# Setup phase of the fused AdaLN and quantised FFN kernel: more warm-up matmuls, w1 rounding moved earlier on ScalarE, w1 transposes split into two halves on TensorE

A Trainium2 kernel in raw Bass, reviewed for correctness before it was run.

## The reference

~~~python
import numpy as np
import jax
import jax.numpy as jnp
def _softmax(x, axis=-1):
    return jax.nn.softmax(x, axis=axis)
def _gelu(x):
    return jax.nn.gelu(x, approximate=True)
def _silu(x):
    return jax.nn.silu(x)
def _sigmoid(x):
    return jax.nn.sigmoid(x)
def _layernorm(x, axis=-1, eps=1e-05):
    m = jnp.mean(x, axis=axis, keepdims=True)
    v = jnp.var(x, axis=axis, keepdims=True)
    return (x - m) / jnp.sqrt(v + eps)
def _scatter_add(tgt, idx, src, axis=0):
    return tgt.at[idx].add(src)
def _segment_sum(src, seg, n):
    return jax.ops.segment_sum(src, seg, n)
kernel_name = 'mk_adaln_ffn_d1_seqx_r4_e36ea9'
def setup_inputs(seed: int=0):
    np.random.seed(seed)
    _w = jnp.asarray
    def _rec_inputs():
        import jax
        import jax.numpy as jnp
        _rk = jax.random.key(seed)
        x = -0.000125 + 0.9999 * jax.random.normal(jax.random.fold_in(_rk, 1), (2, 1024, 256), jnp.float32)
        _lenS = 1024 - jax.random.randint(jax.random.fold_in(_rk, 7), (2,), 0, max(1, 1024 // 4) + 1, jnp.int32)
        _lenS2 = 1024 - jax.random.randint(jax.random.fold_in(_rk, 8), (2,), 0, max(1, 1024 // 4) + 1, jnp.int32)
        cond_512 = 0.00782532 + 1.00527 * jax.random.normal(jax.random.fold_in(_rk, 11), (2, 128), jnp.float32)
        return (x, cond_512)
    x, cond_512 = _rec_inputs()
    def _L0_cond_setup():
        import jax, jax.numpy as jnp
        import numpy as np
        IN_DIM = 256
        OUT_DIM = 256
        MU_DIM = 128
        K = 30
        key = jax.random.key(seed)
        k1, k2, k3, k4, k5 = jax.random.split(key, 5)
        B, S = (16, 512)
        x = jax.random.normal(k1, (B, S, IN_DIM), dtype=jnp.float32)
        mu = jax.random.normal(k2, (B, MU_DIM), dtype=jnp.float32)
        W_dec = jax.random.normal(k3, (MU_DIM, (IN_DIM + 1) * K), dtype=jnp.float32) / np.sqrt(MU_DIM)
        b_dec = jax.random.normal(k4, ((IN_DIM + 1) * K,), dtype=jnp.float32) * 0.01
        V = jax.random.normal(k5, (K, OUT_DIM), dtype=jnp.float32) / np.sqrt(K)
        return {'x': x, 'mu': mu, 'W_dec': W_dec, 'b_dec': b_dec, 'V': V}
    _L0_cond_all = _L0_cond_setup()
    _L0_cond_in = {k: v for k, v in _L0_cond_all.items() if k in ('W_dec', 'b_dec', 'V')}
    del _L0_cond_all
    def _L0_ffn_setup():
        import jax, jax.numpy as jnp
        import numpy as np
        EMBED_DIM = 256
        HIDDEN = 4 * EMBED_DIM
        BATCH, SEQ = (4, 1024)
        EPS = 1e-05
        def _quant_weight(w):
            s = jnp.clip(jnp.mean(jnp.abs(w)), EPS, None)
            wq = jnp.clip(jnp.round(w / s), -1.0, 1.0) * s
            return w + jax.lax.stop_gradient(wq - w)
        def _quant_act(x):
            scale = 127.0 / jnp.clip(jnp.max(jnp.abs(x), axis=-1, keepdims=True), EPS, None)
            xq = jnp.clip(jnp.round(x * scale), -128.0, 127.0) / scale
            return x + jax.lax.stop_gradient(xq - x)
        def _bitlinear(x, w):
            return jnp.einsum('bsi,oi->bso', _quant_act(x), _quant_weight(w))
        key = jax.random.key(seed)
        k1, k2, k3 = jax.random.split(key, 3)
        x = jax.random.normal(k1, (BATCH, SEQ, EMBED_DIM), dtype=jnp.float32)
        w1 = jax.random.normal(k2, (HIDDEN, EMBED_DIM), dtype=jnp.float32) * (1.0 / np.sqrt(EMBED_DIM))
        w2 = jax.random.normal(k3, (EMBED_DIM, HIDDEN), dtype=jnp.float32) * (1.0 / np.sqrt(HIDDEN))
        return {'x': x, 'w1': w1, 'w2': w2}
    _L0_ffn_all = _L0_ffn_setup()
    _L0_ffn_in = {k: v for k, v in _L0_ffn_all.items() if k in ('w1', 'w2')}
    del _L0_ffn_all
    return {'x': x, 'cond_512': cond_512, 'L0_cond_W_dec': _L0_cond_in['W_dec'], 'L0_cond_b_dec': _L0_cond_in['b_dec'], 'L0_cond_V': _L0_cond_in['V'], 'L0_ffn_w1': _L0_ffn_in['w1'], 'L0_ffn_w2': _L0_ffn_in['w2']}
def reference(x, cond_512, L0_cond_W_dec, L0_cond_b_dec, L0_cond_V, L0_ffn_w1, L0_ffn_w2):
    import jax
    import jax.numpy as jnp
    def _L0_cond_ref(x, mu, W_dec, b_dec, V):
        import jax, jax.numpy as jnp
        import numpy as np
        IN_DIM = 256
        OUT_DIM = 256
        MU_DIM = 128
        K = 30
        B = mu.shape[0]
        U = (mu @ W_dec + b_dec).reshape(B, IN_DIM + 1, K)
        param = jnp.einsum('bik,kj->bij', U, V)
        weight = param[:, :-1, :]
        bias = param[:, -1, :]
        out = jnp.einsum('bsd,bde->bse', x, weight)
        out = out + bias[:, None, :]
        return out
    def _L0_ffn_ref(x, w1, w2):
        import jax, jax.numpy as jnp
        import numpy as np
        EMBED_DIM = 256
        HIDDEN = 4 * EMBED_DIM
        BATCH, SEQ = (4, 1024)
        EPS = 1e-05
        def _quant_weight(w):
            s = jnp.clip(jnp.mean(jnp.abs(w)), EPS, None)
            wq = jnp.clip(jnp.round(w / s), -1.0, 1.0) * s
            return w + jax.lax.stop_gradient(wq - w)
        def _quant_act(x):
            scale = 127.0 / jnp.clip(jnp.max(jnp.abs(x), axis=-1, keepdims=True), EPS, None)
            xq = jnp.clip(jnp.round(x * scale), -128.0, 127.0) / scale
            return x + jax.lax.stop_gradient(xq - x)
        def _bitlinear(x, w):
            return jnp.einsum('bsi,oi->bso', _quant_act(x), _quant_weight(w))
        h = jax.nn.gelu(_bitlinear(x, w1), approximate=False)
        return _bitlinear(h, w2)
    x = x + _L0_ffn_ref(_L0_cond_ref(x, cond_512, L0_cond_W_dec, L0_cond_b_dec, L0_cond_V), L0_ffn_w1, L0_ffn_w2)
    return x
_drawn_inputs = setup_inputs
def setup_inputs(seed=0):
    import zlib
    import numpy as np
    out = dict(_drawn_inputs(seed))
    spreads = {}
    factors = {'L0_cond_b_dec': 3.871}
    for name, (base, spread) in spreads.items():
        noise = np.random.default_rng([zlib.crc32(name.encode()), seed]).standard_normal(out[name].shape)
        drawn = base * np.exp(spread * noise) if base else spread * noise
        out[name] = jnp.asarray(drawn.astype(out[name].dtype))
    for name, factor in factors.items():
        out[name] = (out[name] * factor).astype(out[name].dtype)
    return out
~~~

## The kernel before

This version passed the check below.

~~~python
import concourse.bass as bass
from concourse import mybir
from contextlib import ExitStack
FP32 = mybir.dt.float32
BF16 = mybir.dt.bfloat16
I16 = mybir.dt.int16
ALU = mybir.AluOpType
ACT = mybir.ActivationFunctionType
AXX = mybir.AxisListType.X
P = 128
OFFSET = 16384.0
MAGIC = 1.5 * 2 ** 23 + OFFSET
EPS = 1e-5
QMAX = 127.0
def adaln_ffn(nc, x, cond, w_dec, b_dec, v_dec, w1, w2, out):
    B, S, D = x.shape
    MU = cond.shape[1]
    K = v_dec.shape[0]
    H = w1.shape[0]
    TPB = S // P
    NT = B * TPB
    DC = D // P
    HC = H // P
    HALF = H // 2
    assert B == 2 and MU == P and D == 2 * P and H == 8 * P
    FIRST_PAIR, END_PAIR = 1, TPB - 3
    GI = 16
    GN = GI * K
    QUADS = 4
    NQ = D // (GI * QUADS)
    GROUPS = NQ * QUADS
    GPL = 2
    LOADS = GROUPS // GPL
    LOADS_FIRST = 4
    WARM = (8, 2, 2, 2)
    x_v = x.rearrange("b (p t) c -> p b t c", t=TPB)
    out_v = out.rearrange("b (p t) c -> p b t c", t=TPB)
    ctx = ExitStack()
    with ctx:
        def sb(name, shape, dt=FP32):
            return ctx.enter_context(nc.sbuf_tensor(name, shape, dt))
        def pb(name, shape, dt=FP32):
            return ctx.enter_context(nc.psum_tensor(name, shape, dt))
        def sem(name):
            return ctx.enter_context(nc.semaphore(name))
        x_sb = sb("x_sb", [P, B, TPB, D])
        w_dec_sb = sb("w_dec_sb", [P, D * K])
        w_dec_last = sb("w_dec_last", [P, K])
        mu_t = sb("mu_t", [P, B])
        mu_rep = sb("mu_rep", [P, 32 // B, B])
        b_row = sb("b_row", [P, NQ, GN])
        u_row = sb("u_row", [P, NQ, GN])
        warm = sb("warm", [P, 1])
        warm_h = sb("warm_h", [P, 512], BF16)
        b_dec_last = sb("b_dec_last", [K, 1])
        v_sb = sb("v_sb", [K, D])
        w1_sb = sb("w1_sb", [P, HC, D])
        w2_sb = sb("w2_sb", [P, DC, H])
        w1_q = sb("w1_q", [P, HC, D])
        w2_q = sb("w2_q", [P, DC, H])
        ident = sb("ident", [P, P])
        ident_h = sb("ident_h", [P, P], BF16)
        ones = sb("ones", [P, P])
        pick = sb("pick", [P, B, QUADS])
        w1_t = sb("w1_t", [P, DC, H], BF16)
        w2_t = sb("w2_t", [P, HC, D], BF16)
        u_t = sb("u_t", [K, DC, B, P])
        u_last = sb("u_last", [K, B, P])
        w_ada = sb("w_ada", [P, B, DC, D])
        bias_all = sb("bias_all", [P, B, D])
        w1_sum = sb("w1_sum", [P, 2])
        w2_sum = sb("w2_sum", [P, 2])
        w_abs = sb("w_abs", [P, H])
        s1 = sb("s1", [P, 3])
        s2 = sb("s2", [P, 3])
        x_cur = [sb(f"x_cur{k}", [P, D]) for k in range(2)]
        x_t = [sb(f"x_t{k}", [P, DC, P]) for k in range(2)]
        y_sb = [sb(f"y_sb{k}", [P, D]) for k in range(2)]
        y_q = [sb(f"y_q{k}", [P, D]) for k in range(2)]
        yq_t = [sb(f"yq_t{k}", [P, DC, P], BF16) for k in range(2)]
        h_sb = [sb(f"h_sb{k}", [P, H]) for k in range(2)]
        h_q = [sb(f"h_q{k}", [P, H]) for k in range(2)]
        hq_t = [sb(f"hq_t{k}", [P, HC, P], BF16) for k in range(2)]
        o_sb = [sb(f"o_sb{k}", [P, D]) for k in range(2)]
        y_st = [sb(f"y_st{k}", [P, 4]) for k in range(2)]
        h_st = [sb(f"h_st{k}", [P, 4]) for k in range(2)]
        ps_h = [pb(f"ps_h{k}", [P, 2, 512]) for k in range(2)]
        ps_x = pb("ps_x", [P, 512])
        ps_y = pb("ps_y", [P, 512])
        ps_t = pb("ps_t", [P, 512])
        ps_o = pb("ps_o", [P, 512])
        ps_xt = ps_x[:, 0:D].rearrange("p (c q) -> p c q", c=DC)
        ps_yqt = ps_x[:, D:D + D // 2].bitcast(BF16).rearrange("p (c q) -> p c q", c=DC)
        ps_hqt = ps_t[:, :].bitcast(BF16).rearrange("p (c q) -> p c q", c=HC)
        def low_half(t):
            return t.bitcast(BF16).rearrange("p (n two) -> p n two", two=2)[:, :, 0]
        w1_low = low_half(w1_q[:, :, :].rearrange("p t c -> p (t c)")).rearrange("p (t c) -> p t c", t=HC)
        w2_low = low_half(w2_q[:, :, :].rearrange("p a h -> p (a h)")).rearrange("p (a q t) -> p a t q", a=DC, t=HC)
        yq_low = [low_half(y_q[k][:, :]) for k in range(2)]
        hq_low = [low_half(h_q[k][:, :]) for k in range(2)]
        ps_u = [ps_x, ps_y, ps_t, ps_o]
        ps_sum = [ps_h[1][:, 0, 0:1], ps_t[:, 0:1]]
        ps_sel = [bank[0:K, 0:B * P].rearrange("k (b i) -> k b i", b=B) for bank in (ps_x, ps_y)]
        ps_w1t = ps_h[1]
        ps_w2t = [ps_o, ps_t]
        ps_ulast = ps_h[0][0:K, 0, 0:B * P].rearrange("k (b q) -> k b q", b=B)
        ps_bias = ps_h[0][:, 0, :].rearrange("p (b c) -> p b c", b=B)
        ps_w_a0 = ps_h[0][:, 0, :].rearrange("p (b c) -> p b c", b=B)
        ps_w_a1 = [ps_h[0][:, 1, 0:D], ps_h[0][:, 0, 0:D]]
        ps_warm = ps_h[0][:, 1, :]
        s_w1 = [sem(f"w1_loaded{n}") for n in range(2)]
        s_mu = sem("mu_loaded")
        s_brow0 = sem("b_row_zeroed")
        s_brow = sem("b_row_loaded")
        s_small = sem("small_loaded")
        s_wdec = [sem(f"w_dec_loaded{n}") for n in range(LOADS)]
        s_murep = sem("mu_rep_ready")
        s_urow = sem("u_row_copied")
        s_warm = sem("warm_zeroed")
        s_warmh = sem("warm_h_zeroed")
        s_x = [sem(f"x_loaded{n}") for n in range(2)]
        s_w2 = [sem(f"w2_loaded{a}") for a in range(DC)]
        s_ident0 = sem("ident_zeroed")
        s_ident = sem("ident_ready")
        s_identh = sem("ident_bf16_ready")
        s_ones = sem("ones_ready")
        s_wsum = sem("weight_magnitudes_summed")
        s_wtot = sem("weight_magnitudes_totalled")
        s_dve = sem("vector_setup_step")
        s_w1clip = sem("w1_clipped")
        s_s1 = sem("w1_scale_ready")
        s_s2 = sem("w2_scale_ready")
        s_w1q = sem("w1_quantised")
        s_w1t = sem("w1_transposed")
        s_w1c = sem("w1_t_copied")
        s_w2q = sem("w2_quantised")
        s_w2t = sem("w2_transposed")
        s_w2c = sem("w2_t_copied")
        s_u = sem("u_product")
        s_utc = sem("u_t_copied")
        s_sel = sem("u_selected")
        s_wada = sem("w_ada_product")
        s_wadac = sem("w_ada_copied")
        s_w2clip = sem("w2_clipped")
        s_ulast = sem("u_bias_row_product")
        s_ulastc = sem("u_bias_row_ready")
        s_pick0 = sem("pick_zeroed")
        s_pick = sem("pick_ready")
        s_bias = sem("bias_product")
        s_biasc = sem("bias_copied")
        x_cur_ready = sem("x_cur_ready")
        xt_done = sem("xt_done")
        xt_copied = sem("xt_copied")
        y_done = sem("y_done")
        y_sum = sem("y_sum")
        y_max = sem("y_max")
        y_inv = sem("y_inv")
        y_rcp = sem("y_rcp")
        c1_ready = sem("c1_ready")
        yq_ready = sem("yq_ready")
        yqt_done = sem("yqt_done")
        yqt_copied = sem("yqt_copied")
        mm1_done = sem("mm1_done")
        gelu_done = sem("gelu_done")
        h_max = sem("h_max")
        h_inv = sem("h_inv")
        h_rcp = sem("h_rcp")
        c2_ready = sem("c2_ready")
        hq_ready = sem("hq_ready")
        hqt_done = sem("hqt_done")
        hqt_copied = sem("hqt_copied")
        mm2_done = sem("mm2_done")
        out_ready = sem("out_ready")
        store_done = [sem(f"store_done{k}") for k in range(2)]
        def in_loop(j):
            return not isinstance(j, int)
        def live(j):
            return in_loop(j) or 0 <= j < NT
        def x_tile(i, k):
            return x_sb[:, k, i, :] if isinstance(i, int) else x_sb[:, k, bass.ds(i, 1), :].rearrange("p t c -> p (t c)")
        block = ctx.enter_context(nc.Block())
        @block.sync
        def _(sp):
            def load_wdec(n):
                cols = slice(n * GPL * GN, (n + 1) * GPL * GN)
                sp.dma_start(w_dec_sb[:, cols], w_dec[:, cols]).then_inc(s_wdec[n], 16)
            w1_v = w1.rearrange("(p t) c -> p t c", t=HC)
            w2_v = w2.rearrange("(a p) h -> p a h", a=DC)
            with nc.allow_non_contiguous_dma(reason="a few hundred elements"):
                sp.dma_start(mu_t[:, :], cond.rearrange("b m -> m b")).then_inc(s_mu, 16)
                load_wdec(0)
                sp.dma_start(b_dec_last[:, :], b_dec[D * K:].rearrange("(k o) -> k o", o=1)).then_inc(s_small, 16)
                sp.dma_start(w_dec_last[:, :], w_dec[:, D * K:]).then_inc(s_small, 16)
            load_wdec(1)
            sp.dma_start(v_sb[:, :], v_dec).then_inc(s_small, 16)
            sp.wait_ge(s_brow0, 1)
            for b in range(B):
                sp.dma_start(b_row[b:P:32, :, :], b_dec[0:D * K].rearrange("(q g n) -> g q n", g=QUADS, n=GN)).then_inc(s_brow, 16)
            for n in range(2, LOADS_FIRST):
                load_wdec(n)
            for n in range(2):
                half = slice(n * HC // 2, (n + 1) * HC // 2)
                sp.dma_start(w1_sb[:, half, :], w1_v[:, half, :]).then_inc(s_w1[n], 16)
            for n in range(LOADS_FIRST, LOADS):
                load_wdec(n)
            sp.dma_start(x_sb[:, :, 0:2, :], x_v[:, :, 0:2, :]).then_inc(s_x[0], 16)
            for a in range(DC):
                sp.dma_start(w2_sb[:, a, :], w2_v[:, a, :]).then_inc(s_w2[a], 16)
            sp.dma_start(x_sb[:, :, 2:, :], x_v[:, :, 2:, :]).then_inc(s_x[1], 16)
            def store(j, i, k):
                sp.wait_ge(out_ready, j + 1)
                sp.dma_start(out_v[:, k, bass.ds(i, 1), :], o_sb[k][:, :].unsqueeze(1)).then_inc(store_done[k], 16)
            with sp.Fori(0, TPB) as i:
                for k in range(B):
                    store(2 * i + k, i, k)
            for k in range(B):
                sp.wait_ge(store_done[k], 16 * TPB)
        @block.gpsimd
        def _(pool):
            pool.memset(warm_h[:, :], 0.0).then_inc(s_warmh, 1)
            pool.memset(warm[:, :], 0.0).then_inc(s_warm, 1)
            pool.memset(ident[:, :], 0.0).then_inc(s_ident0, 1)
            pool.memset(ones[:, :], 1.0).then_inc(s_ones, 1)
            pool.wait_ge(s_ident0, 1)
            pool.affine_select(out=ident[:, :], in_=ident[:, :], compare_op=ALU.not_equal, fill=1.0, base=0,
                               pattern=[[-1, P]], channel_multiplier=1).then_inc(s_ident, 1)
            pool.wait_ge(s_ident, 1)
            pool.tensor_copy(ident_h[:, :], ident[:, :]).then_inc(s_identh, 1)
            pool.memset(pick[:, :, :], 0.0).then_inc(s_pick0, 1)
            pool.wait_ge(s_pick0, 1)
            pool.affine_select(out=pick[:, :, :], in_=pick[:, :, :], compare_op=ALU.not_equal, fill=1.0,
                               base=0, pattern=[[-1, B], [-32, QUADS]], channel_multiplier=1).then_inc(s_pick, 1)
            def take_x(n, i, k):
                if in_loop(n) or n >= 6:
                    pool.wait_ge(xt_done, n - 1)
                pool.tensor_copy(x_cur[k][:, :], x_tile(i, k)).then_inc(x_cur_ready, 1)
            def scale_y(n, k):
                pool.wait_ge(y_inv, n + 1)
                if in_loop(n) or n >= 2:
                    pool.wait_ge(gelu_done, n - 1)
                pool.tensor_tensor(y_st[k][:, 3:4], y_st[k][:, 1:2], s1[:, 0:1], ALU.mult).then_inc(c1_ready, 1)
            def scale_h(n, k):
                pool.wait_ge(h_inv, n + 1)
                if in_loop(n) or n >= 2:
                    pool.wait_ge(out_ready, n - 1)
                pool.tensor_tensor(h_st[k][:, 3:4], h_st[k][:, 1:2], s2[:, 0:1], ALU.mult).then_inc(c2_ready, 1)
            def slot(j, i, k):
                if live(j - 1):
                    scale_h(j - 1, 1 - k)
                if live(j + 5):
                    take_x(j + 5, i + 2 + k, 1 - k)
                if live(j + 2):
                    scale_y(j + 2, k)
            pool.wait_ge(s_s1, 1)
            scale_y(0, 0)
            scale_y(1, 1)
            pool.wait_ge(s_x[1], 16)
            take_x(4, 2, 0)
            pool.wait_ge(s_s2, 1)
            slot(0, 0, 0)
            slot(1, 0, 1)
            with pool.Fori(FIRST_PAIR, END_PAIR) as i:
                for k in range(2):
                    slot(2 * i + k, i, k)
            for j in range(2 * END_PAIR, NT + 2):
                slot(j, j // 2, j % 2)
        @block.tensor
        def _(pe):
            def transpose_low(dst, src):
                return nc.tensor.transpose(dst, src, ident_h[:, :])
            def transpose_w1():
                for half in range(2):
                    pe.wait_ge(s_w1q, half + 1)
                    for a in range(DC):
                        bank = ps_w1t[:, a, :].bitcast(BF16).rearrange("p (t q) -> p t q", t=HC)
                        for t in range(half * HC // 2, (half + 1) * HC // 2):
                            last = transpose_low(bank[:, t, :], w1_low[:, t, a * P:(a + 1) * P])
                        if half == 1:
                            last.then_inc(s_w1t, 1)
            def transpose_w2():
                pe.wait_ge(s_w2q, 2)
                for r in range(2):
                    bank = ps_w2t[r][:, :].bitcast(BF16).rearrange("p (t a q) -> p t a q", t=HC // 2, a=DC)
                    for t in range(HC // 2):
                        for a in range(DC):
                            last = transpose_low(bank[:, t, a, :], w2_low[:, a, r * (HC // 2) + t, :])
                    last.then_inc(s_w2t, 1)
            def total(part, dst):
                for n in range(2):
                    last = nc.tensor.matmul(dst, ones[:, :], part[:, n:n + 1], start=(n == 0), stop=(n == 1))
                last.then_inc(s_wtot, 1)
            def transpose_x(n, k):
                if not in_loop(n) and n < 4:
                    pe.wait_ge(s_x[0], 16)
                    src = x_tile(n // 2, k)
                else:
                    pe.wait_ge(x_cur_ready, n - 3)
                    src = x_cur[k][:, :]
                if not in_loop(n) and n == 0:
                    pe.wait_ge(s_utc, 1)
                else:
                    pe.wait_ge(xt_copied, n)
                if in_loop(n) or n >= 4:
                    pe.wait_ge(yqt_copied, n - 2)
                for c in range(DC):
                    last = nc.tensor.transpose(ps_xt[:, c, :], src[:, c * P:(c + 1) * P], ident[:, :])
                last.then_inc(xt_done, 1)
            def transpose_yq(n, k):
                pe.wait_ge(yq_ready, n + 1)
                if in_loop(n) or n >= 1:
                    pe.wait_ge(yqt_copied, n)
                for c in range(DC):
                    last = transpose_low(ps_yqt[:, c, :], yq_low[k][:, c * P:(c + 1) * P])
                last.then_inc(yqt_done, 1)
            def product_y(n, k):
                pe.wait_ge(xt_copied, n + 1)
                if not in_loop(n) and n < B:
                    pe.wait_ge(s_wadac, n + 2)
                if in_loop(n) or n >= 1:
                    pe.wait_ge(y_sum, n)
                for c in range(DC):
                    last = nc.tensor.matmul(ps_y[:, 0:D], x_t[k][:, c, :], w_ada[:, k, c, :],
                                            start=(c == 0), stop=(c == DC - 1))
                last.then_inc(y_done, 1)
            def product_1(n, k):
                pe.wait_ge(yqt_copied, n + 1)
                if not in_loop(n) and n == 0:
                    pe.wait_ge(s_w1c, 2)
                if in_loop(n) or n >= 2:
                    pe.wait_ge(gelu_done, n - 1)
                for half in range(2):
                    for c in range(DC):
                        last = nc.tensor.matmul(ps_h[k][:, half, :], yq_t[k][:, c, :],
                                                w1_t[:, c, half * HALF:(half + 1) * HALF],
                                                start=(c == 0), stop=(c == DC - 1))
                last.then_inc(mm1_done, 1)
            def transpose_hq(n, k):
                pe.wait_ge(hq_ready, n + 1)
                if in_loop(n) or n >= 1:
                    pe.wait_ge(hqt_copied, n)
                for t in range(HC):
                    last = transpose_low(ps_hqt[:, t, :], hq_low[k][:, t * P:(t + 1) * P])
                last.then_inc(hqt_done, 1)
            def product_2(n, k):
                pe.wait_ge(hqt_copied, n + 1)
                if in_loop(n) or n >= 1:
                    pe.wait_ge(out_ready, n)
                for t in range(HC):
                    last = nc.tensor.matmul(ps_o[:, 0:D], hq_t[k][:, t, :], w2_t[:, t, :],
                                            start=(t == 0), stop=(t == HC - 1))
                last.then_inc(mm2_done, 1)
            def slot(j, k):
                if live(j):
                    product_1(j, k)
                if live(j + 3):
                    product_y(j + 3, 1 - k)
                if live(j - 1):
                    transpose_hq(j - 1, 1 - k)
                if live(j - 2):
                    product_2(j - 2, k)
                if live(j + 2):
                    transpose_yq(j + 2, k)
                if live(j + 4):
                    transpose_x(j + 4, k)
            def keep_warm(n):
                for _ in range(n):
                    nc.tensor.matmul(ps_warm, warm_h[:, 0:P], warm_h[:, :], start=True, stop=True)
            def product_u(q):
                for g in range(QUADS):
                    n = q * QUADS + g
                    if n % GPL == 0:
                        pe.wait_ge(s_wdec[n // GPL], 16)
                    last = nc.tensor.matmul(ps_u[q][32 * g:32 * g + 32, 0:GN], mu_rep[:, :, :].rearrange("p r b -> p (r b)"),
                                            w_dec_sb[:, n * GN:(n + 1) * GN], start=True, stop=True)
                last.then_inc(s_u, 1)
            def select_u(q):
                a, i0 = q // 2, (q % 2) * (P // 2)
                pe.wait_ge(s_pick, 1)
                pe.wait_ge(s_urow, max(q, a) + 1)
                for i in range(GI):
                    last = nc.tensor.matmul(ps_sel[a][:, :, i0 + i:i0 + P // 2:GI], u_row[:, q, i * K:(i + 1) * K],
                                            pick[:, :, :], start=True, stop=True)
                if q % 2 == 1:
                    last.then_inc(s_sel, 1)
            def product_ulast():
                pe.wait_ge(s_small, 48)
                nc.tensor.matmul(ps_ulast, w_dec_last[:, :], mu_t[:, :].unsqueeze(2).broadcast_to([P, B, P]),
                                 start=True, stop=True).then_inc(s_ulast, 1)
            def decode_bias():
                pe.wait_ge(s_ulastc, 1)
                for b in range(B):
                    last = nc.tensor.matmul(ps_bias[:, b, :], u_last[:, b, :], v_sb[:, :], start=True, stop=True)
                last.then_inc(s_bias, 1)
            def decode(a, b):
                pe.wait_ge(s_utc, a + 1)
                if (a, b) == (0, 0):
                    pe.wait_ge(s_biasc, 1)
                if (a, b) == (1, 1):
                    pe.wait_ge(s_wadac, 1)
                dst = ps_w_a0[:, b, :] if a == 0 else ps_w_a1[b]
                last = nc.tensor.matmul(dst, u_t[:, a, b, :], v_sb[:, :], start=True, stop=True)
                if a == 1 or b == B - 1:
                    last.then_inc(s_wada, 1)
            pe.wait_ge(s_warmh, 1)
            keep_warm(WARM[0])
            pe.wait_ge(s_mu, 16)
            pe.wait_ge(s_murep, 1)
            product_u(0)
            product_ulast()
            keep_warm(WARM[1])
            product_u(1)
            decode_bias()
            select_u(0)
            keep_warm(WARM[2])
            pe.wait_ge(s_ones, 1)
            pe.wait_ge(s_wsum, 2)
            total(w1_sum, ps_sum[0])
            product_u(2)
            select_u(1)
            decode(0, 0)
            decode(0, 1)
            keep_warm(WARM[3])
            product_u(3)
            select_u(2)
            select_u(3)
            transpose_w1()
            decode(1, 0)
            decode(1, 1)
            transpose_x(0, 0)
            transpose_x(1, 1)
            keep_warm(0)
            product_y(0, 0)
            transpose_x(2, 0)
            product_y(1, 1)
            transpose_x(3, 1)
            transpose_yq(0, 0)
            product_y(2, 0)
            transpose_yq(1, 1)
            pe.wait_ge(s_wsum, 4)
            total(w2_sum, ps_sum[1])
            slot(0, 0)
            transpose_w2()
            pe.wait_ge(s_w2c, 2)
            slot(1, 1)
            with pe.Fori(FIRST_PAIR, END_PAIR) as i:
                for k in range(2):
                    slot(2 * i + k, k)
            for j in range(2 * END_PAIR, NT + 2):
                slot(j, j % 2)
        @block.scalar
        def _(act):
            def copy_q(dst, src):
                return nc.scalar.activation(dst, src.bitcast(I16), ACT.Copy, bias=-OFFSET)
            def copy_xt(n, k, bank_written=None):
                act.wait_ge(xt_done, n + 1)
                if in_loop(n) or n >= 2:
                    act.wait_ge(y_done, n - 1)
                nc.scalar.copy(x_t[k][:, :, :], ps_xt).then_inc(xt_copied, 1)
            def copy_yqt(n, k):
                act.wait_ge(yqt_done, n + 1)
                if in_loop(n) or n >= 2:
                    act.wait_ge(mm1_done, n - 1)
                copy_q(yq_t[k][:, :, :], ps_yqt).then_inc(yqt_copied, 1)
            def quantise_y(n, k):
                act.wait_ge(y_rcp, n + 1)
                if in_loop(n) or n >= 2:
                    act.wait_ge(yqt_done, n - 1)
                nc.scalar.activation(y_q[k][:, :], y_sb[k][:, :], ACT.Copy, bias=MAGIC,
                                     scale=y_st[k][:, 2:3]).then_inc(yq_ready, 1)
            def magnitudes(w_half, part):
                nc.scalar.activation(w_abs[:, :], w_half, ACT.Abs, accum_out=part).then_inc(s_wsum, 1)
            def gelu(n, k):
                act.wait_ge(mm1_done, n + 1)
                act.wait_ge(c1_ready, n + 1)
                if in_loop(n) or n >= 2:
                    act.wait_ge(hq_ready, n - 1)
                nc.scalar.activation(h_sb[k][:, :], ps_h[k][:, :, :].rearrange("p a n -> p (a n)"), ACT.Gelu,
                                     scale=y_st[k][:, 3:4]).then_inc(gelu_done, 1)
            def copy_hqt(n, k):
                act.wait_ge(hqt_done, n + 1)
                if in_loop(n) or n >= 2:
                    act.wait_ge(mm2_done, n - 1)
                copy_q(hq_t[k][:, :, :], ps_hqt).then_inc(hqt_copied, 1)
            def slot(j, k):
                if live(j):
                    gelu(j, k)
                if live(j + 2):
                    quantise_y(j + 2, k)
                if live(j - 1):
                    copy_hqt(j - 1, 1 - k)
                if live(j + 4):
                    act.wait_ge(xt_done, j + 5)
                if live(j + 2):
                    copy_yqt(j + 2, k)
                if live(j + 4):
                    copy_xt(j + 4, k)
            act.wait_ge(s_warm, 1)
            nc.scalar.activation(warm[:, :], warm[:, :], ACT.Gelu)
            def copy_w1t(a):
                act.wait_ge(s_w1t, a + 1)
                copy_q(w1_t[:, a, :], ps_w1t[:, a, :].bitcast(BF16)).then_inc(s_w1c, 1)
            def round_w1(n):
                half = slice(n * HC // 2, (n + 1) * HC // 2)
                act.wait_ge(s_w1clip, n + 1)
                act.wait_ge(s_s1, 2)
                nc.scalar.activation(w1_q[:, half, :], w1_q[:, half, :], ACT.Copy, bias=MAGIC,
                                     scale=s1[:, 2:3]).then_inc(s_w1q, 1)
            def round_w2(a):
                act.wait_ge(s_w2clip, a + 1)
                act.wait_ge(s_s2, 2)
                nc.scalar.activation(w2_q[:, a, :], w2_q[:, a, :], ACT.Copy, bias=MAGIC,
                                     scale=s2[:, 2:3]).then_inc(s_w2q, 1)
            def copy_w2t(r):
                act.wait_ge(s_w2t, r + 1)
                copy_q(w2_t[:, r * (HC // 2):(r + 1) * (HC // 2), :], ps_w2t[r][:, :].bitcast(BF16)).then_inc(s_w2c, 1)
            act.wait_ge(s_bias, 1)
            nc.scalar.copy(bias_all[:, :, :], ps_bias).then_inc(s_biasc, 1)
            act.wait_ge(s_w1[1], 16)
            magnitudes(w1_sb[:, HC // 2:, :].rearrange("p t c -> p (t c)"), w1_sum[:, 1:2])
            act.wait_ge(s_sel, 1)
            nc.scalar.copy(u_t[:, 0, :, :], ps_sel[0]).then_inc(s_utc, 1)
            act.wait_ge(s_wada, 1)
            nc.scalar.copy(w_ada[:, :, 0, :], ps_w_a0).then_inc(s_wadac, 1)
            round_w1(0)
            round_w1(1)
            copy_w1t(0)
            copy_w1t(1)
            copy_xt(0, 0)
            copy_xt(1, 1)
            copy_xt(2, 0)
            quantise_y(0, 0)
            act.wait_ge(xt_done, 4)
            act.wait_ge(yqt_done, 1)
            copy_xt(3, 1)
            copy_yqt(0, 0)
            quantise_y(1, 1)
            copy_yqt(1, 1)
            act.wait_ge(s_w2[1], 16)
            magnitudes(w2_sb[:, 1, :], w2_sum[:, 1:2])
            slot(0, 0)
            round_w2(0)
            round_w2(1)
            copy_w2t(0)
            copy_w2t(1)
            slot(1, 1)
            with act.Fori(FIRST_PAIR, END_PAIR) as i:
                for k in range(2):
                    slot(2 * i + k, k)
            for j in range(2 * END_PAIR, NT + 2):
                slot(j, j % 2)
        @block.vector
        def _(dve):
            steps = [0]
            def step(ins):
                steps[0] += 1
                ins.then_inc(s_dve, 1)
                dve.wait_ge(s_dve, steps[0])
            def magnitudes(w_half, part):
                nc.vector.tensor_reduce(part, w_half, AXX, ALU.add, apply_absolute_value=True).then_inc(s_wsum, 1)
            def weight_scales(s, n, ready):
                dve.wait_ge(s_wtot, n)
                step(nc.vector.tensor_scalar(s[:, 0:1], ps_sum[n - 1], 1.0 / (H * D), EPS, ALU.mult, ALU.max))
                nc.vector.tensor_scalar(s[:, 1:2], s[:, 0:1], -1.0, None, ALU.mult).then_inc(ready, 1)
                nc.vector.reciprocal(s[:, 2:3], s[:, 0:1]).then_inc(ready, 1)
            def add_bias(n, k):
                dve.wait_ge(y_done, n + 1)
                if in_loop(n) or n >= 2:
                    dve.wait_ge(yq_ready, n - 1)
                nc.vector.tensor_tensor(y_sb[k][:, :], ps_y[:, 0:D], bias_all[:, k, :], ALU.add).then_inc(y_sum, 1)
            def y_maximum(n, k):
                dve.wait_ge(y_sum, n + 1)
                nc.vector.tensor_reduce(y_st[k][:, 0:1], y_sb[k][:, :], AXX, ALU.max,
                                        apply_absolute_value=True).then_inc(y_max, 1)
            def y_inverse(n, k):
                dve.wait_ge(y_max, n + 1)
                if in_loop(n) or n >= 2:
                    dve.wait_ge(c1_ready, n - 1)
                nc.vector.tensor_scalar(y_st[k][:, 1:2], y_st[k][:, 0:1], EPS, 1.0 / QMAX,
                                        ALU.max, ALU.mult).then_inc(y_inv, 1)
            def y_scale(n, k):
                dve.wait_ge(y_inv, n + 1)
                nc.vector.reciprocal(y_st[k][:, 2:3], y_st[k][:, 1:2]).then_inc(y_rcp, 1)
            def h_maximum(n, k):
                dve.wait_ge(gelu_done, n + 1)
                nc.vector.tensor_reduce(h_st[k][:, 0:1], h_sb[k][:, :], AXX, ALU.max,
                                        apply_absolute_value=True).then_inc(h_max, 1)
            def h_inverse(n, k):
                dve.wait_ge(h_max, n + 1)
                if in_loop(n) or n >= 2:
                    dve.wait_ge(c2_ready, n - 1)
                nc.vector.tensor_scalar(h_st[k][:, 1:2], h_st[k][:, 0:1], EPS, 1.0 / QMAX,
                                        ALU.max, ALU.mult).then_inc(h_inv, 1)
            def h_scale(n, k):
                dve.wait_ge(h_inv, n + 1)
                nc.vector.reciprocal(h_st[k][:, 2:3], h_st[k][:, 1:2]).then_inc(h_rcp, 1)
            def quantise_h(n, k):
                dve.wait_ge(h_rcp, n + 1)
                if in_loop(n) or n >= 2:
                    dve.wait_ge(hqt_done, n - 1)
                nc.vector.tensor_scalar(h_q[k][:, :], h_sb[k][:, :], h_st[k][:, 2:3], MAGIC,
                                        ALU.mult, ALU.add).then_inc(hq_ready, 1)
            def output(n, i, k):
                dve.wait_ge(mm2_done, n + 1)
                dve.wait_ge(c2_ready, n + 1)
                if in_loop(i) or i >= 1:
                    dve.wait_ge(store_done[k], 16 * i)
                nc.vector.scalar_tensor_tensor(o_sb[k][:, :], ps_o[:, 0:D], h_st[k][:, 3:4], x_tile(i, k),
                                               ALU.mult, ALU.add).then_inc(out_ready, 1)
            def slot(j, i, k):
                if live(j):
                    h_maximum(j, k)
                if live(j + 3):
                    add_bias(j + 3, 1 - k)
                if live(j):
                    h_inverse(j, k)
                if live(j + 3):
                    y_maximum(j + 3, 1 - k)
                if live(j):
                    h_scale(j, k)
                if live(j + 3):
                    y_inverse(j + 3, 1 - k)
                if live(j):
                    quantise_h(j, k)
                if live(j + 3):
                    y_scale(j + 3, 1 - k)
                if live(j - 2):
                    output(j - 2, i - 1, k)
            def add_b_dec(q):
                dve.wait_ge(s_u, q + 1)
                nc.vector.tensor_tensor(u_row[:, q, :], ps_u[q][:, 0:GN], b_row[:, q, :], ALU.add).then_inc(s_urow, 1)
            def clip_w1(n):
                half = slice(n * HC // 2, (n + 1) * HC // 2)
                nc.vector.tensor_scalar(w1_q[:, half, :], w1_sb[:, half, :], s1[:, 1:2], s1[:, 0:1],
                                        ALU.max, ALU.min).then_inc(s_w1clip, 1)
            nc.vector.memset(b_row[:, :, :], 0.0).then_inc(s_brow0, 1)
            dve.wait_ge(s_mu, 16)
            nc.vector.tensor_copy(mu_rep[:, :, :], mu_t[:, :].unsqueeze(1).broadcast_to([P, 32 // B, B])).then_inc(s_murep, 1)
            dve.wait_ge(s_ulast, 1)
            nc.vector.tensor_scalar(u_last[:, :, :], ps_ulast, b_dec_last[:, 0:1], None, ALU.add).then_inc(s_ulastc, 1)
            dve.wait_ge(s_brow, 16 * B)
            add_b_dec(0)
            add_b_dec(1)
            dve.wait_ge(s_w1[0], 16)
            magnitudes(w1_sb[:, 0:HC // 2, :].rearrange("p t c -> p (t c)"), w1_sum[:, 0:1])
            weight_scales(s1, 1, s_s1)
            dve.wait_ge(s_s1, 2)
            clip_w1(0)
            clip_w1(1)
            add_b_dec(2)
            add_b_dec(3)
            dve.wait_ge(s_sel, 2)
            nc.vector.tensor_copy(u_t[:, 1, :, :], ps_sel[1]).then_inc(s_utc, 1)
            for b in range(B):
                dve.wait_ge(s_wada, b + 2)
                nc.vector.tensor_copy(w_ada[:, b, 1, :], ps_w_a1[b]).then_inc(s_wadac, 1)
            def first_y(n, k):
                dve.wait_ge(s_biasc, 1)
                add_bias(n, k)
                y_maximum(n, k)
                y_inverse(n, k)
                y_scale(n, k)
            def clip_w2(a):
                nc.vector.tensor_scalar(w2_q[:, a, :], w2_sb[:, a, :], s2[:, 1:2], s2[:, 0:1],
                                        ALU.max, ALU.min).then_inc(s_w2clip, 1)
            first_y(0, 0)
            first_y(1, 1)
            dve.wait_ge(s_w2[0], 16)
            magnitudes(w2_sb[:, 0, :], w2_sum[:, 0:1])
            first_y(2, 0)
            weight_scales(s2, 2, s_s2)
            dve.wait_ge(s_s2, 2)
            clip_w2(0)
            clip_w2(1)
            slot(0, 0, 0)
            slot(1, 0, 1)
            with dve.Fori(FIRST_PAIR, END_PAIR) as i:
                for k in range(2):
                    slot(2 * i + k, i, k)
            for j in range(2 * END_PAIR, NT + 2):
                slot(j, j // 2, j % 2)
_INS = ['x', 'cond_512', 'L0_cond_W_dec', 'L0_cond_b_dec', 'L0_cond_V', 'L0_ffn_w1', 'L0_ffn_w2']
_OUT = (2, 1024, 256)
def kernel(**inputs):
    import numpy as _np
    import concourse.bacc as _bacc
    from concourse import mybir as _mybir
    from concourse.bass_utils import run_bass_kernel_spmd as _run
    nc = _bacc.Bacc("TRN2", target_bir_lowering=False, num_devices=1)
    arrays, args = {}, []
    for name in _INS:
        a = _np.ascontiguousarray(inputs[name])
        arrays[f"in_{name}_dram"] = a
        args.append(nc.dram_tensor(f"in_{name}_dram", a.shape, _mybir.dt.from_np(a.dtype), kind="ExternalInput").ap())
    args.append(nc.dram_tensor("out_dram", _OUT, FP32, kind="ExternalOutput").ap())
    adaln_ffn(nc, *args)
    r = _run(nc, [arrays], core_ids=[0])
    return r.results[0]["out_dram"]
~~~

## The change

The change shortens the setup before the main loop and keeps the PE clock from dropping back. More `keep_warm` matmuls on a zeroed tile fill the places where TensorE waits for loads or for other engines. ScalarE rounds both halves of w1 as soon as they are clipped, before it copies the decoded `u_t` and `w_ada`. TensorE can then transpose the first half of w1 ahead of `select_u(2)` and `select_u(3)`, and the second half after them.

~~~diff
--- before.py
+++ after.py
@@ -31,9 +31,9 @@
     GROUPS = NQ * QUADS
     GPL = 2
     LOADS = GROUPS // GPL
     LOADS_FIRST = 4
-    WARM = (8, 2, 2, 2)
+    WARM = (8, 4, 4, 10, 2, 4, 3, 4)
     x_v = x.rearrange("b (p t) c -> p b t c", t=TPB)
     out_v = out.rearrange("b (p t) c -> p b t c", t=TPB)
     ctx = ExitStack()
     with ctx:
@@ -267,17 +267,16 @@
         @block.tensor
         def _(pe):
             def transpose_low(dst, src):
                 return nc.tensor.transpose(dst, src, ident_h[:, :])
-            def transpose_w1():
-                for half in range(2):
-                    pe.wait_ge(s_w1q, half + 1)
-                    for a in range(DC):
-                        bank = ps_w1t[:, a, :].bitcast(BF16).rearrange("p (t q) -> p t q", t=HC)
-                        for t in range(half * HC // 2, (half + 1) * HC // 2):
-                            last = transpose_low(bank[:, t, :], w1_low[:, t, a * P:(a + 1) * P])
-                        if half == 1:
-                            last.then_inc(s_w1t, 1)
+            def transpose_w1(half):
+                pe.wait_ge(s_w1q, half + 1)
+                for a in range(DC):
+                    bank = ps_w1t[:, a, :].bitcast(BF16).rearrange("p (t q) -> p t q", t=HC)
+                    for t in range(half * HC // 2, (half + 1) * HC // 2):
+                        last = transpose_low(bank[:, t, :], w1_low[:, t, a * P:(a + 1) * P])
+                    if half == 1:
+                        last.then_inc(s_w1t, 1)
             def transpose_w2():
                 pe.wait_ge(s_w2q, 2)
                 for r in range(2):
                     bank = ps_w2t[r][:, :].bitcast(BF16).rearrange("p (t a q) -> p t a q", t=HC // 2, a=DC)
@@ -409,27 +408,31 @@
             product_ulast()
             keep_warm(WARM[1])
             product_u(1)
             decode_bias()
+            keep_warm(WARM[2])
             select_u(0)
-            keep_warm(WARM[2])
+            keep_warm(WARM[3])
             pe.wait_ge(s_ones, 1)
             pe.wait_ge(s_wsum, 2)
             total(w1_sum, ps_sum[0])
+            keep_warm(WARM[4])
             product_u(2)
+            keep_warm(WARM[5])
             select_u(1)
+            keep_warm(WARM[6])
             decode(0, 0)
             decode(0, 1)
-            keep_warm(WARM[3])
+            keep_warm(WARM[7])
             product_u(3)
+            transpose_w1(0)
             select_u(2)
             select_u(3)
-            transpose_w1()
+            transpose_w1(1)
             decode(1, 0)
             decode(1, 1)
             transpose_x(0, 0)
             transpose_x(1, 1)
-            keep_warm(0)
             product_y(0, 0)
             transpose_x(2, 0)
             product_y(1, 1)
             transpose_x(3, 1)
@@ -516,14 +519,14 @@
             act.wait_ge(s_bias, 1)
             nc.scalar.copy(bias_all[:, :, :], ps_bias).then_inc(s_biasc, 1)
             act.wait_ge(s_w1[1], 16)
             magnitudes(w1_sb[:, HC // 2:, :].rearrange("p t c -> p (t c)"), w1_sum[:, 1:2])
+            round_w1(0)
+            round_w1(1)
             act.wait_ge(s_sel, 1)
             nc.scalar.copy(u_t[:, 0, :, :], ps_sel[0]).then_inc(s_utc, 1)
             act.wait_ge(s_wada, 1)
             nc.scalar.copy(w_ada[:, :, 0, :], ps_w_a0).then_inc(s_wadac, 1)
-            round_w1(0)
-            round_w1(1)
             copy_w1t(0)
             copy_w1t(1)
             copy_xt(0, 0)
             copy_xt(1, 1)
~~~

## The check

The check is the build for the chip, then a run in the instruction-level simulator with its race detector on. The run must end, and the outputs must be finite and agree with the reference within bounds. The ways it can end:

A. it passes
B. a data race: two accesses to the same memory (SBUF, PSUM or DRAM) that nothing orders, a PSUM bank conflict among them
C. a semaphore race: a wait that different increments can meet, or an increment or clear that is not ordered with a wait and can change what the wait sees
D. deadlock or hang: instructions wait on each other for ever, whether the build finds the cycle, the simulator stops, or the run times out
E. NaN or inf turns up in an output or on the way
F. wrong values: finite, but they differ from the reference by more than the check allows
G. a read of memory that was never written or still holds another tile's data, or an access out of bounds
H. the build refuses the kernel: no space, an operand or instruction that the hardware rules do not allow, or a check of the builder such as low-precision accumulation
I. the chip stops the program with an error

## The review, before the run

**Warm-up matmuls.** `ps_warm = ps_h[0][:, 1, :]` is bank 1 of `ps_h[0]`. Its only other setup user is `ps_w_a1[0]`, written by `decode(1, 0)` after the last `keep_warm`. Nobody reads the bank before that, and all its writers are on PE. ScalarE's reads of `ps_bias` and `ps_w_a0` are in bank 0. `warm_h` is covered by `s_warmh`. The tuple has eight entries and indices 0 to 7 are used. Safe.

**Split transposes.** `transpose_w1(0)` writes both banks of `ps_h[1]`, and bank 0 held `ps_sum[0]`. Its wait `s_w1q >= 1` follows `round_w1(0)`, which waits for `s_s1 >= 2`, so VectorE has already read the sum. `select_u(2)` and `select_u(3)` write `ps_y`, another bank. `s_w1t` is still incremented once per bank, in half 1 only. The bf16 transposes do not accumulate. Safe.

**Early rounding, deadlock.** `round_w1` needs `s_w1clip` and `s_s1`, hence `s_wtot >= 1`, hence `total(w1_sum, ...)`. PE reaches that through `s_urow >= 1`, `s_ulastc` and `s_wsum >= 2`. ScalarE's share of `s_wsum` is issued before the rounding. `decode(0, 0)` then waits for `s_utc`, which ScalarE gives after both roundings. VectorE's clips come before `add_b_dec(2)`. There is no cycle.

**s_utc and s_wsum.** Both have increments from ScalarE and VectorE. VectorE's `s_utc` increment needs `s_sel >= 2`, which PE issues after its own wait for `s_utc >= 1`, so that wait has one possible source. `s_wsum >= 2` needs both first increments, and the second pair comes after `s_wtot`. Safe.

**s_wadac, the least trusted place.** It takes one increment from ScalarE (`w_ada[:, :, 0, :]`, reading `ps_w_a0`) and two from VectorE (`w_ada[:, b, 1, :]`). `decode(1, 1)` runs `pe.wait_ge(s_wadac, 1)` and then overwrites bank 0 of `ps_h[0]`, which ScalarE's copy reads. The wait must therefore mean ScalarE's increment.

In the old order ScalarE issued that copy before `round_w1(0)`. PE waited for `s_w1q` in `transpose_w1` before `decode(1, 0)`, so ScalarE's increment preceded `decode(1, 0)`. VectorE's first increment waits for `s_wada >= 2`, which `decode(1, 0)` gives, so it always came second.

In the new order `s_w1q` reaches 2 before ScalarE starts the `u_t` copy, so it says nothing about the `w_ada` copy. After `decode(0, 1)` raises `s_wada` to 1, PE waits, apart from `s_pick`, already met, only for:
- `s_wdec`;
- `s_w1q`, already met;
- `s_urow` 3 and 4, from VectorE;
- `s_utc >= 2`, completed by VectorE after `s_sel >= 2`.

None of these depends on ScalarE's `w_ada` copy. `decode(1, 0)` can raise `s_wada` to 2 and VectorE can raise `s_wadac` from 0 to 1 while ScalarE has not finished. The wait `s_wadac >= 1` can then be met by either engine's increment, and the two are unordered. If VectorE's comes first, `decode(1, 1)` overwrites bank 0 under ScalarE's read.

In likely timing ScalarE wins easily: one 512-column copy against four warm-ups, four fp32 products, many transposes and the selections. The values would then be right, but a detector that reasons by order can still object. The wait precedes the conflicting write, so the semaphore finding should come before a data race on the bank.

**Later waits on s_wadac.** `product_y(0, 0)` first waits for `xt_copied >= 1`, which ScalarE gives after its `w_ada` copy, so its wait for 2 is sound. `product_y(1, 1)` waits for 3, all the increments.

**Data layout.** The unordered writes to `w_ada` by ScalarE and VectorE interleave in bytes but are disjoint. The split `x_sb` loads have the same pattern and passed before.

**Numerics.** The magic-number rounding, scales, shapes and dtypes are unchanged. No uninitialised read is added.

Chances: A 16%, B 11%, C 68%, D 1%, E 0.5%, F 1%, G 1%, H 1%, I 0.5%.

Forecast: C

## The result

The version failed with a semaphore race.

~~~text
SemaphoreRace: DVE (I-1080) increments semaphore 142:w_ada_copied from 1 to 2 and is not ordered after PE (I-404)'s wait for it >= 1, which can be met by Activation (I-850) (incremented it to 1) and also by this update: on hardware the wait may pass after either.
~~~

## The repair

A later version passed the same check. Against the failing version:

~~~diff
--- before.py
+++ after.py
@@ -140,7 +140,7 @@
         s_utc = sem("u_t_copied")
         s_sel = sem("u_selected")
         s_wada = sem("w_ada_product")
-        s_wadac = sem("w_ada_copied")
+        s_wadac = [sem(f"w_ada_copied{a}") for a in range(DC)]
         s_w2clip = sem("w2_clipped")
         s_ulast = sem("u_bias_row_product")
         s_ulastc = sem("u_bias_row_ready")
@@ -314,7 +314,8 @@
             def product_y(n, k):
                 pe.wait_ge(xt_copied, n + 1)
                 if not in_loop(n) and n < B:
-                    pe.wait_ge(s_wadac, n + 2)
+                    pe.wait_ge(s_wadac[0], 1)
+                    pe.wait_ge(s_wadac[1], n + 1)
                 if in_loop(n) or n >= 1:
                     pe.wait_ge(y_sum, n)
                 for c in range(DC):
@@ -395,7 +396,7 @@
                 if (a, b) == (0, 0):
                     pe.wait_ge(s_biasc, 1)
                 if (a, b) == (1, 1):
-                    pe.wait_ge(s_wadac, 1)
+                    pe.wait_ge(s_wadac[0], 1)
                 dst = ps_w_a0[:, b, :] if a == 0 else ps_w_a1[b]
                 last = nc.tensor.matmul(dst, u_t[:, a, b, :], v_sb[:, :], start=True, stop=True)
                 if a == 1 or b == B - 1:
@@ -525,7 +526,7 @@
             act.wait_ge(s_sel, 1)
             nc.scalar.copy(u_t[:, 0, :, :], ps_sel[0]).then_inc(s_utc, 1)
             act.wait_ge(s_wada, 1)
-            nc.scalar.copy(w_ada[:, :, 0, :], ps_w_a0).then_inc(s_wadac, 1)
+            nc.scalar.copy(w_ada[:, :, 0, :], ps_w_a0).then_inc(s_wadac[0], 1)
             copy_w1t(0)
             copy_w1t(1)
             copy_xt(0, 0)
@@ -655,7 +656,7 @@
             nc.vector.tensor_copy(u_t[:, 1, :, :], ps_sel[1]).then_inc(s_utc, 1)
             for b in range(B):
                 dve.wait_ge(s_wada, b + 2)
-                nc.vector.tensor_copy(w_ada[:, b, 1, :], ps_w_a1[b]).then_inc(s_wadac, 1)
+                nc.vector.tensor_copy(w_ada[:, b, 1, :], ps_w_a1[b]).then_inc(s_wadac[1], 1)
             def first_y(n, k):
                 dve.wait_ge(s_biasc, 1)
                 add_bias(n, k)
~~~

## Why

The fault is a wait on `s_wadac` that two engines can meet. ScalarE increments the semaphore once, after `nc.scalar.copy(w_ada[:, :, 0, :], ps_w_a0)`. VectorE increments it twice, after its copies into `w_ada[:, b, 1, :]`. The only wait for a value of 1 is in `decode(1, 1)`: `pe.wait_ge(s_wadac, 1)`.

That wait protects bank 0 of `ps_h[0]`. `decode(1, 1)` writes `ps_w_a1[1]`, which is `ps_h[0][:, 0, 0:D]`, and ScalarE's copy reads the same bank as `ps_w_a0`. So the wait has to mean ScalarE's increment.

**Before the change.** ScalarE issued the copy and then `round_w1(0)` and `round_w1(1)`, whose increments go to `s_w1q`. PE waited for `s_w1q` in `transpose_w1()`, ahead of `decode(1, 0)`. ScalarE's increment was therefore ordered before `decode(1, 0)`. The value was already 1 by order when PE reached the wait, so VectorE's increments could not be what met it. That version passed.

**After the change.** Both `round_w1` calls come before the copy, so `s_w1q` says nothing about it. Between `decode(0, 1)` and `decode(1, 1)`, PE waits for `s_wdec`, `s_w1q`, `s_urow`, `s_pick`, `s_utc` and, in `decode(1, 1)` itself, `s_wadac`. Apart from `s_wadac`, none needs ScalarE's copy of `ps_w_a0`.

VectorE's first copy needs `dve.wait_ge(s_wada, b + 2)`, that is 2 for `b = 0`. `decode(1, 0)` gives that value, and it stands in PE's program before the wait in `decode(1, 1)`. VectorE's increment is therefore unordered both with that wait and with ScalarE's increment.

The message fits this. ScalarE has one increment on the semaphore and took it to 1 in this run. The DVE update "from 1 to 2" is then VectorE's first, for `b = 0`. PE's wait for `>= 1` is the one in `decode(1, 1)`, since the other waits on this semaphore ask for 2 and 3. In the run ScalarE was first; the complaint is that nothing guarantees it.

**The repair.** `s_wadac` becomes a list of two semaphores.
- ScalarE's copy increments only `s_wadac[0]`, and `decode(1, 1)` waits for `s_wadac[0]` to reach 1. A single increment can meet that wait, and it also orders ScalarE's read of the bank before PE's overwrite.
- VectorE's copies increment only `s_wadac[1]`. `product_y` waits for `s_wadac[0] >= 1` and `s_wadac[1] >= n + 1`, which matches the order in which VectorE writes `b = 0` and `b = 1`.

This cures the fault. The missing order now exists, and the later version passed. Every changed line of the repair belongs to the split. The new `pe.wait_ge(s_wadac[0], 1)` in `product_y` is already implied by the same wait in `decode(1, 1)` and does no harm.

The context lines of the repair show the `w_ada` copy still followed directly by `copy_w1t(0)`, and no line of the repair touches the early rounding, the warm-up matmuls or the split transposes. These could all stay.

**Not settled.** By reading, moving the two `round_w1` calls is what removed the order. With ScalarE's old order, the split transposes would still wait on `s_w1q` before `decode(1, 0)`. Putting only those two calls back is not run. How often VectorE could really come first is not shown.

## On a chip

It could do harm: if VectorE's increment came first, `decode(1, 1)` could write bank 0 of `ps_h[0]` while ScalarE reads it, and the Trainium skill's PSUM page says such an overlap raises a collision error and leaves colliding reads mostly wrong. ScalarE was first in the simulated run, and PE has four warm-up matmuls, `product_u(3)`, two selections and the w1 transposes to issue before `decode(1, 0)`, so the bad order looks rare; this rests on that page and the code, and nothing was run on a chip.

## The review in hindsight

The forecast was right, and so was the cause. The deciding step was to ask what the wait in `decode(1, 1)` must mean, "The wait must therefore mean ScalarE's increment", and then to look for what used to guarantee it. The review found the guarantee in `s_w1q`, a semaphore for another purpose, and saw that it was lost: "it says nothing about the `w_ada` copy". Listing PE's remaining waits between `decode(0, 1)` and `decode(1, 0)` closed the question.

One side argument is loose. The review put the semaphore finding ahead of a bank race because "The wait precedes the conflicting write". The tool reported at VectorE's increment from 1 to 2, in a run where ScalarE had met the wait. In that run the wait itself put ScalarE's read before PE's write, which is the better reason to expect the semaphore finding and not a data race.

## What to carry to other kernels

When instructions are moved earlier on one engine, list every later instruction on that engine whose completion was implied by the moved instructions' semaphore. An order that held only through a semaphore meant for something else can disappear without any wait being edited. For each semaphore that more than one engine increments, check for every wait below the full count that one known set of increments brings it to that value whatever the timing (`s_wsum >= 2` here needs both first increments, in either order); if not, a semaphore for each producer is one repair, as here.
